# A change to a kernel

A Trainium2 kernel in raw Bass. Each change is traced through the code before it is run; then its result is given, and at the end why.

## The inputs

The reference program's inputs, by name, type and shape:

~~~text
x: float32 [2, 1024, 256]
ctx_1024: float32 [2, 154, 256]
L0_xattn_Wq: float32 [256, 256]
L0_xattn_b_q: float32 [256]
L0_xattn_Wk: float32 [256, 256]
L0_xattn_b_k: float32 [256]
L0_xattn_Wv: float32 [256, 256]
L0_xattn_b_v: float32 [256]
L0_xattn_Wo: float32 [256, 256]
L0_xattn_b_o: float32 [256]
L0_ffn_fast_b: float32 [16, 16]
L0_ffn_w_fc: float32 [1024, 256]
L0_ffn_w_proj: float32 [256, 1024]
L0_ffn_u: float32 [1024, 16]
L0_ffn_v: float32 [16, 256]
L0_ffn_gate: float32 []
L1_xattn_wq_w: float32 [256, 256]
L1_xattn_wk_w: float32 [256, 256]
L1_xattn_wv_w: float32 [256, 256]
L1_xattn_dense_w: float32 [256, 256]
L1_xattn_wq_b: float32 [256]
L1_xattn_wk_b: float32 [256]
L1_xattn_wv_b: float32 [256]
L1_xattn_dense_b: float32 [256]
L1_ffn_w_queries: float32 [256, 256]
L1_ffn_keys: float32 [4, 128, 2, 32]
L1_ffn_down_embed: float32 [4096, 256]
L1_ffn_up_embed: float32 [4096, 256]
L1_ffn_w_gate: float32 [512, 256]
L1_ffn_w_up: float32 [512, 256]
L1_ffn_w_down: float32 [256, 512]
L2_xattn_Wq: float32 [256, 256]
L2_xattn_Wk: float32 [256, 256]
L2_xattn_Wv: float32 [256, 256]
L2_xattn_Wo: float32 [256, 256]
L2_ffn_gate_weight: float32 [8, 256]
L2_ffn_w_gate: float32 [8, 128, 256]
L2_ffn_w_up: float32 [8, 128, 256]
L2_ffn_w_down: float32 [8, 256, 128]
L2_ffn_ws_gate: float32 [256, 256]
L2_ffn_ws_up: float32 [256, 256]
L2_ffn_ws_down: float32 [256, 256]
L3_xattn_Wq: float32 [256, 256]
L3_xattn_bq: float32 [256]
L3_xattn_Wk: float32 [256, 256]
L3_xattn_bk: float32 [256]
L3_xattn_Wv: float32 [256, 256]
L3_xattn_bv: float32 [256]
L3_xattn_Wo: float32 [256, 256]
L3_xattn_bo: float32 [256]
L3_ffn_Wg: float32 [256, 8]
L3_ffn_We: float32 [8, 256, 256]
L3_ffn_be: float32 [8, 256]
~~~

## The kernel

This version passes the check below. Parts that the changes do not touch are left out, as marked.

~~~python
from contextlib import ExitStack
import concourse.bass as bass
import numpy as np
from concourse import mybir
FP, BF, U32 = mybir.dt.float32, mybir.dt.bfloat16, mybir.dt.uint32
ALU, ACT, AX = mybir.AluOpType, mybir.ActivationFunctionType, mybir.AxisListType
P = 128
STOP = None
B, T, D = 2, 1024, 256
S = 154
H, DH = 16, 16
KT = D // P
NCH, CH = 4, 512
TI = CH // P
SR = S - P
SP_ = 160
# ... lines 17 to 22 left out
U = SP_ // 16
EXT = T + SP_
TOPC = 6
RING, GRP = 20, 4
NG = PH * TOPK // GRP
Q_PARTS, K_PARTS = (0, 0, 0, 1, 1, 1, 2), (0, 1, 2, 0, 1, 2, 0)
# ... lines 29 to 34 left out
ATTN_PACK = dict(wq=KT * D, wk=KT * D, wv=KT * D, wo=KT * D, bq=2, bk=2, bv=D, bo=D)
# ... lines 36 to 65 left out
def build(nc, io, stop=None):
    phases = schedule()[:stop]
# ... lines 68 to 71 left out
    def next_front(n):
        f = sum(m <= n for m in fronts)
        if f >= len(fronts):
            return None
        m = fronts[f]
        kind, b, _ = phases[n]
        if phases[m][0] == "ffn3" and phases[m - 1][0] == "out3":
            return f if kind == "out3" and b == 1 else None
        return f if n == (fronts[f - 1] if f else 0) else None
    def stack_of(n):
        return n + 1 if n + 1 < len(phases) and phases[n + 1][0] == "attn" else None
# ... lines 83 to 85 left out
    with ctx:
        def sb(name, shape, dt=FP):
            return ctx.enter_context(nc.sbuf_tensor(name, shape, dt))
        def sem(name):
            return ctx.enter_context(nc.semaphore(name))
        x_sb = sb("x_sb", [P, NCH * TI, D])
# ... lines 92 to 97 left out
        AC, AN = columns(ATTN_PACK)
        CC, CN = columns(CORR_PACK)
# ... lines 100 to 103 left out
        KC, KN = columns(CONST_PACK)
# ... lines 105 to 107 left out
        wattn = sb("wattn", [P, max(AN, CN)])
# ... lines 109 to 111 left out
        ringb = sb("ring", [P, RING * 2 * D])
# ... lines 113 to 117 left out
        psum = ctx.enter_context(nc.psum_tensor("psum", [P, 8, 512], FP))
        scrq = nc.dram_tensor("scr_queries", (3, D, CH), BF).ap()
        scrk = nc.dram_tensor("scr_keys", (3, D, B * SP_), BF).ap()
        scr1 = nc.dram_tensor("scr_corr", (4, P, T + 16), FP).ap()
        scr2 = nc.dram_tensor("scr_roll", (32, 2 * T), FP).ap()
        scrv = nc.dram_tensor("scr_v", (B, SP_, D), FP).ap()
# ... lines 124 to 129 left out
        selh = const[:, KC["selh"]].rearrange("p (a m) -> p a m", a=4)
        valid = const[0:1, KC["valid"]]
        def w(name, kt=KT, where=wattn, cols=AC):
            return where[:, cols[name]].rearrange("p (k n) -> p k n", k=kt)
# ... lines 134 to 146 left out
        ld_const, ld_x, ld_ctx, ld_rope = sem("ld_const"), sem("ld_x"), sem("ld_ctx"), sem("ld_rope")
        ld_attn = sem("ld_attn")
        ld_f0, ld_f1, ld_f2, ld_f3 = sem("ld_f0"), sem("ld_f1"), sem("ld_f2"), sem("ld_f3")
        ends = {e: sem(f"end_{e}") for e in ("pe", "act", "dve")}
        ld_late = sem("ld_late")
        fr_var, fr_std, fr_xn, fr_tp, fr_ev = (sem(s) for s in ("fr_var", "fr_std", "fr_xn", "fr_tp", "fr_ev"))
        kv_k, kv_kt, kv_v, kv_z, kv_m, kv_p, kv_wr, kv_rd = (
            sem(s) for s in ("kv_k", "kv_kt", "kv_v", "kv_z", "kv_m", "kv_p", "kv_wr", "kv_rd"))
# ... lines 155 to 162 stand in the diff
        f1_q, f1_qt, f1_sim, f1_tk, f1_g, f1_sg, f1_hm, f1_y, f1_x = (
            sem(s) for s in ("f1_q", "f1_qt", "f1_sim", "f1_tk", "f1_g", "f1_sg", "f1_hm", "f1_y", "f1_x"))
        f1_sc, f1_se, f1_idx, f1_dot, f1_sd, f1_acc = (
            sem(s) for s in ("f1_sc", "f1_se", "f1_idx", "f1_dot", "f1_sd", "f1_acc"))
        gathered = [sem(f"gathered{i}") for i in range(RING // GRP)]
        f2_lg, f2_sc, f2_g, f2_sg, f2_hm, f2_y, f2_x = (
            sem(s) for s in ("f2_lg", "f2_sc", "f2_g", "f2_sg", "f2_hm", "f2_y", "f2_x"))
        f3_lg, f3_ls, f3_ex, f3_gt, f3_gp, f3_gs, f3_b, f3_y, f3_x = (
            sem(s) for s in ("f3_lg", "f3_ls", "f3_ex", "f3_gt", "f3_gp", "f3_gs", "f3_b", "f3_y", "f3_x"))
        k3_k, k3_kt, k3_v, k3_vs, k3_wr, k3_rd, k3_st = (
            sem(s) for s in ("k3_k", "k3_kt", "k3_v", "k3_vs", "k3_wr", "k3_rd", "k3_st"))
        q3_q, q3_s = sem("q3_q"), sem("q3_s")
        co_c, co_s, co_wr, co_rd, co_m = (sem(s) for s in ("co_c", "co_s", "co_wr", "co_rd", "co_m"))
        tp_c, tp_n, tp_e, tp_r, tp_wr, tp_rd = (sem(s) for s in ("tp_c", "tp_n", "tp_e", "tp_r", "tp_wr", "tp_rd"))
        o3_o, o3_s, o3_y, o3_x = (sem(s) for s in ("o3_o", "o3_s", "o3_y", "o3_x"))
        own_dve, own_act, own_pool = sem("own_dve"), sem("own_act"), sem("own_pool")
        stored, end_pool = sem("stored"), sem("end_pool")
        block = ctx.enter_context(nc.Block())
        def normed(f):
            kind, _, c = phases[fronts[f]]
            return xg[c % 3] if kind == "ffn1" else xa
        def enter(eng, me, n):
            if n:
                for e, s in ends.items():
                    if e != me:
                        eng.wait_ge(s, n)
# ... lines 189 to 210 left out
        def A(at, n):
            return bufA[:, at:at + n]
# ... lines 213 to 216 left out
        ot = A(1024, 1024).rearrange("p (g n) -> p g n", g=2)
# ... lines 218 to 259 left out
        ring = ringb[:, :].rearrange("p (s n) -> p s n", s=RING)
# ... lines 261 to 281 left out
        gate3 = A(256, 32)
        gatet = A(512, 512)
        k3t = A(0, 2 * B * SP_).rearrange("p (g n) -> p g n", g=2)
        v3m = A(1024, 512).rearrange("p (b n) -> p b n", b=B)
# ... lines 286 to 293 stand in the diff
        topw, topj, topjf, rsum3 = A(7552, 8), A(7560, 8).bitcast(U32), A(7568, 8), A(7576, 8)
        topm = A(7584, 8)
        rollw, rollt = ringb[:, 0:T], [ringb[:, (1 + z) * T:(2 + z) * T] for z in range(2)]
        def kst(b, g):
# ... lines 298 to 301 left out
        def roll(a):
            return rolls[:, a * (T + SP_):(a + 1) * (T + SP_)]
        @block.tensor
        def _(eng):
            mm = eng.matmul
            def front(f):
                if f is None:
                    return
                eng.wait_ge(fr_xn, TI * (f + 1))
                if f:
                    eng.wait_ge(fr_ev, KT * f)
                if stacks_before(f):
                    eng.wait_ge(sk_p, stacks_before(f))
                for kt in range(KT):
                    for i in range(TI):
                        ins = eng.transpose(psum[:, 6 + kt, i * P:(i + 1) * P], normed(f)[:, i, kt * P:(kt + 1) * P], ident)
                    ins.then_inc(fr_tp, 1)
            def stack(n):
                if n is None:
                    return
                f = front_of[n]
                eng.wait_ge(fr_ev, KT * (f + 1))
                for g in range(2):
                    for kt in range(KT):
                        ins = mm(bank(6 + g), w("wq")[:, kt, g * P:(g + 1) * P], xt[:, kt, :], start=kt == 0, stop=kt == KT - 1)
                ins.then_inc(sk_q, 1)
            def kv(n, layer):
                enter(eng, "pe", n)
# ... lines 330 to 352 left out
            def attn(n, layer, c):
                k, b = instance(n), c // 2
                enter(eng, "pe", n)
                eng.wait_ge(kv_rd, 16 * B * NB * (layer + 1))
# ... lines 357 to 372 left out
                def weigh(G):
                    eng.wait_ge(at_ex, 12 * k + 3 * G + 3)
                    if G:
                        eng.wait_ge(at_ou, 4 * k + G)
                    p = probs[G % 2]
                    mm(bank(5), vrest(b)[:, G, :], p[:, 4, :], start=True, stop=False, skip_group_check=True)
                    for j in range(4):
                        h = 4 * G + j
                        ins = mm(psum[32 * j:32 * j + 32, 5, :], vmain(b)[:, h * 32:h * 32 + 32], p[:, j, :],
                                 start=False, stop=True, skip_group_check=True)
                    ins.then_inc(at_pv, 1)
                for G in range(G4):
                    for a in range(2):
                        if G:
                            eng.wait_ge(at_ex, 12 * k + 3 * (G - 1) + a + 1)
                        for z in range(2):
                            ins = mm(bank(2 * a + z), keys(b)[0:MROW + 1, 4 * G + 2 * a + z, 0:P],
# ... lines 390 to 393 left out
                    for j in range(4):
                        ins = mm(psum[32 * j:32 * j + 32, 4, :], keys(b)[0:MROW + 1, 4 * G + j, P:SP_],
# ... lines 396 to 399 left out
                    if G == 0:
                        front(next_front(n))
                    if G == 1:
                        stack(stack_of(n))
                weigh(G4 - 1)
                eng.wait_ge(at_ou, 4 * (k + 1))
                for i in range(TI):
                    for G in range(G4):
                        ins = eng.transpose(psum[:, i, G * P:(G + 1) * P], oun[:, G, i * P:(i + 1) * P], ident)
                    ins.then_inc(at_tt, 1)
                for i in range(TI):
                    eng.wait_ge(at_on, 4 * k + i + 1)
                    for g in range(2):
                        ins = eng.transpose(psum[:, 4 + g, i * P:(i + 1) * P], onorm[:, i, g * P:(g + 1) * P], ident)
                ins.then_inc(at_tb, 1)
# ... lines 415 to 422 stand in the diff
                eng.wait_ge(tn_w, 1)
                mm(psum[0:RANK, 0, 0:D], f0("fbt")[0:RANK, :], f0("v")[0:RANK, :], start=True, stop=True).then_inc(tn_z, 1)
                eng.wait_ge(tn_zs, 1)
                for m in range(8):
                    if m >= 2:
                        eng.wait_ge(tn_nat, m - 1)
                    mm(psum[:, 1 + m % 2, 0:D], utg[0:RANK, m * P:(m + 1) * P], lowv[0:RANK, :],
                       start=True, stop=True).then_inc(tn_u, 1)
                eng.wait_ge(tn_nat, 10)
                for t in range(8):
                    if t >= 2:
                        eng.wait_ge(tn_ev, t - 1)
                    for z in range(4):
                        if t < 4:
                            kt, m = t // 2, 4 * (t % 2) + z
                            src = fcnat[:, m, kt * P:(kt + 1) * P]
                        else:
                            mo = 4 * (t - 4) + z
                            m, o = mo // 2, mo % 2
                            src = projnat[:, o, m * P:(m + 1) * P]
                        ins = eng.transpose(psum[:, 4 + t % 2, z * P:(z + 1) * P], src, ident)
                    ins.then_inc(tn_tp, 1)
            def ffn0(n, c):
                k, x = instance(n), xt
                enter(eng, "pe", n)
                eng.wait_ge(fr_ev, KT * (front_of[n] + 1))
                for m in range(8):
                    if m >= 4:
                        eng.wait_ge(f0_r, 8 * k + m - 3)
                    for kt in range(KT):
                        ins = mm(bank(m % 4), fc_t[:, kt, m * P:(m + 1) * P], x[:, kt, :], start=kt == 0, stop=kt == KT - 1)
                    ins.then_inc(f0_h, 1)
                front(next_front(n))
                eng.wait_ge(f0_sq, 8 * k + 8)
                for i in range(TI):
                    if i >= 2:
                        eng.wait_ge(f0_x, 4 * k + i - 1)
                    for m in range(8):
                        ins = mm(psum[:, 4 + i % 2, 0:D], hid0[:, m, i * P:(i + 1) * P], proj_t[:, m, :], start=m == 0, stop=m == 7)
                    ins.then_inc(f0_y, 1)
            def ffn1(n, c):
                k, x = instance(n), xt
                enter(eng, "pe", n)
                eng.wait_ge(ld_f1, 16)
                eng.wait_ge(fr_ev, KT * (front_of[n] + 1))
                for p in range(2):
                    for kt in range(KT):
                        ins = mm(bank(p), w1("wq")[:, kt, p * P:(p + 1) * P], x[:, kt, :], start=kt == 0, stop=kt == KT - 1)
                    ins.then_inc(f1_q, 1)
                eng.wait_ge(f1_qt, 2 * k + 2)
                def similarities(i):
                    if i >= 2:
                        eng.wait_ge(f1_tk, 4 * k + i - 1)
                    for p in range(2):
                        ins = mm(bank(2 * (i % 2) + p), q1[:, p, i * P:(i + 1) * P], w1("keys")[:, p, :], start=True, stop=True)
# ... lines 478 to 480 left out
                for m in range(4):
                    if m:
                        eng.wait_ge(f1_hm, 4 * k + m)
                    for r, name in enumerate(("wg", "wu")):
                        for kt in range(KT):
                            ins = mm(bank(4 + r), w1(name)[:, kt, m * P:(m + 1) * P], x[:, kt, :], start=kt == 0, stop=kt == KT - 1)
# ... lines 487 to 500 stand in the diff
                eng.wait_ge(ld_f2, 16)
                eng.wait_ge(fr_ev, KT * (front_of[n] + 1))
                for i in range(TI):
                    for kt in range(KT):
                        ins = mm(psum[:, 5, i * E2:(i + 1) * E2], x[:, kt, i * P:(i + 1) * P], w2("gate")[:, kt, :],
# ... lines 506 to 508 left out
                for m in range(M2):
                    if m >= 2:
                        eng.wait_ge(f2_hm, M2 * k + m - 1)
                    for r in range(2):
                        for kt in range(KT):
                            ins = mm(bank(2 * (m % 2) + r), gu[:, kt, m, r, :], x[:, kt, :], start=kt == 0, stop=kt == KT - 1)
                    ins.then_inc(f2_g, 1)
                front(next_front(n))
                stack(stack_of(n))
                eng.wait_ge(f2_hm, M2 * (k + 1))
                down = w2("down", M2)
                for y in range(TI * 9):
# ... lines 521 to 524 left out
                    for m in ms:
                        ins = mm(psum[:, y % 5, 0:D], hm2[:, m, i * P:(i + 1) * P], down[:, m, :], start=m == ms[0], stop=m == ms[-1])
                    ins.then_inc(f2_y, 1)
            def ffn3(n, c):
                k, x = instance(n), xt
                enter(eng, "pe", n)
                eng.wait_ge(ld_f3, 16)
                eng.wait_ge(fr_ev, KT * (front_of[n] + 1))
                for i in range(TI):
                    for kt in range(KT):
                        ins = mm(psum[:, 5, i * E3:(i + 1) * E3], x[:, kt, i * P:(i + 1) * P], w3("gate")[:, kt, :],
# ... lines 536 to 550 left out
                front(next_front(n))
                eng.wait_ge(f3_gs, k + 1)
                for i in range(TI):
                    ins = mm(psum[:, 4 + i // 2, (i % 2) * D:(i % 2 + 1) * D], gatet[0:E3, i * P:(i + 1) * P],
                             wf[0:E3, F3["be"]], start=True, stop=True)
                ins.then_inc(f3_b, 1)
            def kv3(n):
                enter(eng, "pe", n)
                eng.wait_ge(ld_attn, 16 * 4)
                eng.wait_ge(ld_late, 16)
                for g in range(2):
                    for kt in range(KT):
                        ins = mm(psum[:, g, 0:B * S], w("wk", KT, wattn, CC)[:, kt, g * P:(g + 1) * P], ctxt[:, kt, :],
                                 start=kt == 0, stop=kt == KT - 1)
                ins.then_inc(k3_k, 1)
                for b in range(B):
                    for r, (a, z) in enumerate(((0, P), (P, SP_))):
                        o = psum[0:z - a, 2 + b, r * D:(r + 1) * D]
                        for kt in range(KT):
                            mm(o, ctxr[:, kt, b * SP_ + a:b * SP_ + z], w("wv", KT, wattn, CC)[:, kt, :], start=kt == 0, stop=False)
                        ins = mm(o, valid[:, a:z], wattn[0:1, CC["bv"]], start=False, stop=True)
                ins.then_inc(k3_v, 1)
            def q3(n, c):
                k, x = instance(n), xt
                enter(eng, "pe", n)
                eng.wait_ge(fr_ev, KT * (front_of[n] + 1))
                for g in range(2):
                    for kt in range(KT):
                        ins = mm(bank(g), w("wq", KT, wattn, CC)[:, kt, g * P:(g + 1) * P], x[:, kt, :], start=kt == 0, stop=kt == KT - 1)
                ins.then_inc(q3_q, 1)
                front(next_front(n))
            def corr(n, b):
                enter(eng, "pe", n)
                for g in range(2):
                    for N in range(2):
                        for u in range(U):
# ... lines 587 to 597 stand in the diff
                enter(eng, "pe", n)
                eng.wait_ge(tp_rd, 16 * 4)
                for g in range(2):
                    for N in range(2):
                        for u in range(U):
                            at = SP_ - 16 * u + N * 512
                            ins = mm(bank(2 * g + N), vst(b, g)[:, u, :], roll(2 * b + g)[:, at:at + 512],
                                     start=u == 0, stop=u == U - 1)
                        ins.then_inc(o3_o, 1)
                front(next_front(n))
                eng.wait_ge(o3_s, 4 * b + 4)
                for i in range(8):
                    if i >= 2:
                        eng.wait_ge(o3_x, 8 * b + i - 1)
                    for g in range(2):
                        mm(psum[:, 4 + i % 2, 0:D], ot3[:, g, i * P:(i + 1) * P], w("wo", KT, wattn, CC)[:, g, :],
                           start=g == 0, stop=False)
                    mm(psum[:, 4 + i % 2, 0:D], valid[:, 0:P], wattn[0:1, CC["bo"]], start=False, stop=True).then_inc(o3_y, 1)
# ... lines 616 to 622 stand in the diff
        def _(eng):
            act = eng.activation
            own = Own(eng, own_act)
            def front(f):
                if f is None:
                    return
                for kt in range(KT):
                    eng.wait_ge(fr_tp, KT * f + kt + 1)
                    act(xt[:, kt, :], bank(6 + kt), ACT.Copy).then_inc(fr_ev, 1)
            def stack(n):
                if n is None or phases[n][1] == 2:
                    return
                eng.wait_ge(sk_q, instance(n) + 1)
                for g in range(2):
                    act(qf[:, g, :], bank(6 + g), ACT.Identity, bias=bqs[:, g:g + 1], scale=0.25).then_inc(sk_f, 1)
                    act(qparts[:, 0, g, :], bank(6 + g), ACT.Identity, bias=bqs[:, g:g + 1], scale=0.25).then_inc(sk_f, 1)
# ... lines 639 to 645 left out
            def deviation(f):
                if f is None:
                    return
                kind, layer, c = phases[fronts[f]]
                if (kind, layer) == ("attn", 2):
                    gather_steps(gather.rest(c))
                if kind == "ffn1" and c >= 3:
# ... lines 653 to 655 left out
            def kv(n, layer):
                enter(eng, "act", n)
# ... lines 658 to 660 left out
                for g in range(2):
                    act(kts[:, g, :, 0:S], psum[:, g, 0:B * S].rearrange("p (b s) -> p b s", b=B), ACT.Identity,
                        bias=wattn[:, AC["bk"].start + g:AC["bk"].start + g + 1]).then_inc(kv_kt, 1)
# ... lines 664 to 670 left out
            def attn(n, layer, c):
                k = instance(n)
                enter(eng, "act", n)
                gather_steps(gather.take(STEPS["attn"][0]))
# ... lines 675 to 678 left out
                def unload(G):
                    eng.wait_ge(at_pv, 4 * k + G + 1)
                    act(oun[:, G, :], bank(5), ACT.Copy).then_inc(at_ou, 1)
# ... lines 682 to 703 left out
                gather_steps(gather.take(STEPS["attn"][3]))
                eng.wait_ge(at_tb, k + 1)
                for g in range(2):
                    act(ot[:, g, :], bank(4 + g), ACT.Copy).then_inc(at_ot, 1)
                gather_steps(gather.take(STEPS["attn"][4]))
                gather_steps(gather.take(STEPS["attn"][5]))
            def tern(n):
                enter(eng, "act", n)
# ... lines 712 to 722 left out
            def ffn0(n, c):
                k = instance(n)
                enter(eng, "act", n)
                deviation(next_front(n))
# ... lines 727 to 729 left out
                front(next_front(n))
            def ffn1(n, c):
                k = instance(n)
                enter(eng, "act", n)
                deviation(next_front(n))
# ... lines 735 to 738 left out
                for m in range(4):
                    eng.wait_ge(f1_g, 4 * k + m + 1)
                    act(sg1[:, m % 2, :], bank(4), ACT.Silu).then_inc(f1_sg, 1)
# ... lines 742 to 750 stand in the diff
                gather.named += TI * NG
                gather_steps(gather.take(STEPS["ffn1"][5]))
            def ffn2(n, c):
                k = instance(n)
                enter(eng, "act", n)
                deviation(next_front(n))
# ... lines 757 to 767 left out
                front(next_front(n))
                stack(stack_of(n))
                for _ in range(TI):
                    gather_steps(gather.take(STEPS["ffn2"][2]))
            def ffn3(n, c):
                k = instance(n)
                enter(eng, "act", n)
                deviation(next_front(n))
# ... lines 776 to 779 left out
                front(next_front(n))
            def kv3(n):
                enter(eng, "act", n)
                eng.wait_ge(k3_k, 1)
                for g in range(2):
                    for b in range(B):
                        act(k3t[:, g, b * SP_:b * SP_ + S], psum[:, g, b * S:(b + 1) * S], ACT.Identity,
                            bias=wattn[:, CC["bk"].start + g:CC["bk"].start + g + 1]).then_inc(k3_kt, 1)
                eng.wait_ge(k3_v, 1)
                for b in range(B):
                    act(v3m[:, b, :], psum[:, 2 + b, 0:D], ACT.Copy).then_inc(k3_vs, 1)
                    act(v3r[0:32, b, :], psum[0:32, 2 + b, D:2 * D], ACT.Copy).then_inc(k3_vs, 1)
            def q3(n, c):
                k = instance(n)
                enter(eng, "act", n)
                deviation(next_front(n))
                eng.wait_ge(q3_q, k + 1)
                at = (c % 2) * CH
                for g in range(2):
                    bias = wattn[:, CC["bq"].start + g:CC["bq"].start + g + 1]
                    act(qx[:, g, at:at + CH], bank(g), ACT.Identity, bias=bias)
                    if c % 2 == 0:
                        act(qx[:, g, T:EXT], psum[:, g, 0:SP_], ACT.Identity, bias=bias)
# ... lines 803 to 808 stand in the diff
                    act(c1[g][:, T:T + 16], psum[:, 2 * g, 0:16], ACT.Copy).then_inc(co_s, 1)
            def top(n):
                enter(eng, "act", n)
                eng.wait_ge(tp_n, 1)
                act(topw[0:32, 0:8], topw[0:32, 0:8], ACT.Exp).then_inc(tp_e, 1)
            def out3(n, b):
                enter(eng, "act", n)
                deviation(next_front(n))
                for g in range(2):
                    for N in range(2):
                        eng.wait_ge(o3_o, 4 * b + 2 * g + N + 1)
                        act(ot3[:, g, N * 512:(N + 1) * 512], bank(2 * g + N), ACT.Copy).then_inc(o3_s, 1)
                front(next_front(n))
            for n, (kind, layer, c) in enumerate(phases):
                {"kv": lambda: kv(n, layer), "attn": lambda: attn(n, layer, c), "tern": lambda: tern(n),
                 "ffn0": lambda: ffn0(n, c), "ffn1": lambda: ffn1(n, c), "ffn2": lambda: ffn2(n, c), "ffn3": lambda: ffn3(n, c),
                 "kv3": lambda: kv3(n), "q3": lambda: q3(n, c), "corr": lambda: corr(n, layer), "top": lambda: top(n),
                 "out3": lambda: out3(n, layer)}[kind]()
                leave(eng, "act")
                gather_steps(gather.take(STEPS[kind][-1] if kind in STEPS else 0))
        @block.vector
        def _(eng):
# ... lines 831 to 835 left out
            def accumulate():
                g = len(added)
                c, i, base, s = g // (TI * NG), g // NG % TI, GRP * (g % (RING // GRP)), g % 4
                x, at = x_sb[:, c * TI + i, :], g % (TI * NG) * GRP
# ... lines 840 to 843 left out
                for j in range(GRP):
                    ins = stt(x, ring[:, base + j, D:2 * D], ew[:, s, j:j + 1], x, ALU.mult, ALU.add)
# ... lines 846 to 866 left out
            def front(f):
                if f is None:
                    return
                kind, layer, c = phases[fronts[f]]
                if (kind, layer) == ("attn", 2):
                    gather_all(c)
                if kind == "ffn1":
                    gather_all(c - 3)
                for i in range(TI):
                    own.mark(eng.bn_stats(stats[:, i, :], x_sb[:, c * TI + i, :]))
                own.wait()
                for i in range(TI):
                    own.mark(eng.bn_aggr(mv[:, i, :], stats[:, i, :]))
                own.wait()
                ts(vare[:, :], mv[:, :, 1], EPS, None, ALU.add).then_inc(fr_var, 1)
                eng.wait_ge(fr_std, f + 1)
                own.link(eng.reciprocal(rstd[:, :], stdev[:, :]))
                if f:
                    eng.wait_ge(fr_tp, KT * f)
                for i in range(TI):
                    ts(normed(f)[:, i, :], x_sb[:, c * TI + i, :], mv[:, i, 0:1], rstd[:, i:i + 1], ALU.subtract, ALU.mult)\
                        .then_inc(fr_xn, 1)
# ... lines 889 to 894 left out
            def stack(n):
                if n is None:
                    return
                k, (_, layer, c) = instance(n), phases[n]
                if layer == 2:
                    eng.wait_ge(sk_q, k + 1)
                    at = (c % 2) * CH
                    cos, sin = rope[:, at:at + CH], rope[:, T + at:T + at + CH]
                    for g in range(2):
                        own.mark(stt(qf[:, g, :], bank(6 + g), 0.25, cos, ALU.mult, ALU.mult))
                        own.link(eng.stream_shuffle(qsw, bank(6 + g), SWAP))
                        own.link(stt(qsw, qsw, 0.25, sin, ALU.mult, ALU.mult))
                        own.link(tt(qf[:, g, :], qf[:, g, :], qsw, ALU.add))
                    own.link(eng.tensor_copy(qparts[:, 0], qf))
                else:
                    eng.wait_ge(sk_f, 4 * (k + 1))
                split(qf, [qparts[:, z] for z in range(3)]).then_inc(sk_p, 1)
            def kv(n, layer):
# ... lines 913 to 924 left out
                if layer == 2:
# ... lines 926 to 932 left out
                    own.link(tt(kts, kts, ksw, ALU.add))
                own.link(eng.tensor_copy(kparts[:, 0], kts))
                split(kts, [kparts[:, z] for z in range(3)]).then_inc(kv_p, 1)
                stack(stack_of(n))
                eng.wait_ge(kv_v, layer + 1)
                eng.wait_ge(kv_z, 1)
                for b in range(B):
# ... lines 940 to 946 left out
            def attn(n, layer, c):
                k = instance(n)
                enter(eng, "dve", n)
                for u, (i, h0, h1) in enumerate(MAX_UNITS):
# ... lines 951 to 960 left out
                    if u == 5:
                        gather_steps(gather.take(STEPS["attn"][0]))
                front(next_front(n))
                gather_steps(gather.take(STEPS["attn"][1]))
                stack(stack_of(n))
                gather_steps(gather.take(STEPS["attn"][2]))
                for i in range(TI):
                    eng.wait_ge(at_tt, 4 * k + i + 1)
                    sums_and_values = psum[:, i, :].rearrange("p (h n) -> p h n", h=H)
                    own.link(eng.reciprocal(oden[:, i, :], sums_and_values[:, :, DH]))
                    tt(onorm[:, i, :].rearrange("p (h d) -> p h d", h=H), sums_and_values[:, :, 0:DH],
                       cast(oden[:, i, :].unsqueeze(2), [P, H, DH]), ALU.mult).then_inc(at_on, 1)
# ... lines 973 to 978 stand in the diff
                gather_steps(gather.take(STEPS["attn"][5]))
            def tern(n):
                enter(eng, "dve", n)
                eng.wait_ge(ld_f0, 16)
                ts(utg[0:RANK, :], utg[0:RANK, :], f0("gate")[0:RANK, :], None, ALU.mult).then_inc(tn_w, 1)
                own.mark(eng.tensor_reduce(absum[:, 0:8], fcnat, AX.X, ALU.add, apply_absolute_value=True))
                own.link(eng.tensor_reduce(absum[:, 8:10], projnat, AX.X, ALU.add, apply_absolute_value=True))
# ... lines 986 to 989 left out
                for r in range(10):
# ... lines 991 to 993 left out
                    if r < 8:
                        own.link(tt(nat, tplus[:, 0:n_], tminus[:, 0:n_], ALU.subtract))
                        eng.wait_ge(tn_u, r + 1)
                        tt(nat, nat, psum[:, 1 + r % 2, 0:D], ALU.add).then_inc(tn_nat, 1)
# ... lines 998 to 1000 left out
            def ffn0(n, c):
                k = instance(n)
                enter(eng, "dve", n)
                front(next_front(n))
# ... lines 1005 to 1010 left out
            def ffn1(n, c):
                k = instance(n)
                enter(eng, "dve", n)
                front(next_front(n))
# ... lines 1015 to 1033 left out
                own.link(tt(sums, cast(topv[:, 0].unsqueeze(3), [P, R, 8, 8]), cast(topv[:, 1].unsqueeze(2), [P, R, 8, 8]), ALU.add))
                for r in range(R):
                    own.mark(eng.max(best[:, r, :], sums[:, r].rearrange("p i j -> p (i j)")))
                own.wait()
                ex = ex1.rearrange("p (r k) -> p r k", r=R)
                tt(ex, best, cast(best[:, :, 0:1], [P, R, 8]), ALU.subtract).then_inc(f1_sc, 1)
# ... lines 1040 to 1045 stand in the diff
                for z in range(2):
                    own.mark(eng.tensor_copy(psidef[z], pside[z]))
                own.wait()
                for z in range(2):
# ... lines 1050 to 1058 left out
                own.link(stt(rowf, pick[0], float(NKEY), pick[1], ALU.mult, ALU.add))
# ... lines 1060 to 1062 left out
                own.link(eng.reduce_sum(esum, ex, AX.X))
                own.link(eng.reciprocal(erec, esum))
                tt(prob[c % 3][:, :].rearrange("p (r k) -> p r k", r=R), ex, cast(erec.unsqueeze(2), [P, R, 8]), ALU.mult).then_inc(f1_idx, 1)
                for i in range(TI):
# ... lines 1067 to 1073 stand in the diff
                k = instance(n)
                enter(eng, "dve", n)
                front(next_front(n))
                gather_steps(gather.take(STEPS["ffn2"][0]))
                eng.wait_ge(f2_sc, k + 1)
                best_two(sc2, tv2, ti2, tf2)
                own.link(tt(s2[0], tv2[:, :, 0], tv2[:, :, 1], ALU.add))
                own.link(ts(s2[1], s2[0], 1e-20, None, ALU.add))
# ... lines 1082 to 1088 left out
                stack(stack_of(n))
                for y in range(TI * 9):
# ... lines 1091 to 1094 left out
                    src = psum[:, y % 5, 0:D]
                    ins = add_x(c, i, src) if e == 8 else stt(
                        x_sb[:, c * TI + i, :], src, comb2[0][:, i, e:e + 1], x_sb[:, c * TI + i, :], ALU.mult, ALU.add)
# ... lines 1098 to 1100 left out
            def best_two(src, tv, ti, tf):
                for i in range(TI):
                    own.mark(eng.max(tv[:, i, :], src[:, i * 8:(i + 1) * 8]))
                own.wait()
                for i in range(TI):
                    own.mark(eng.max_index(ti[:, i, :], tv[:, i, :], src[:, i * 8:(i + 1) * 8]))
# ... lines 1107 to 1118 left out
            def ffn3(n, c):
# ... lines 1120 to 1133 left out
                own.link(tt(s3[2], tv3[:, :, 0], tv3[:, :, 1], ALU.add))
# ... lines 1135 to 1137 left out
                for y in range(TI * 4):
# ... lines 1139 to 1142 left out
                    for r in range(2):
                        e = 2 * (y % 4) + r
                        ins = stt(x_sb[:, c * TI + i, :], psum[:, y % 4, r * D:(r + 1) * D], comb3[0][:, i, e:e + 1],
                                  x_sb[:, c * TI + i, :], ALU.mult, ALU.add)
# ... lines 1147 to 1153 left out
            def kv3(n):
                enter(eng, "dve", n)
                for g in range(2):
                    for b in range(B):
                        own.mark(eng.memset(k3t[:, g, b * SP_ + S:(b + 1) * SP_], 0.0))
                own.wait()
                eng.wait_ge(k3_kt, 4)
                shape = [P, U, 8, 16]
                mask = cast(mask8.unsqueeze(1).unsqueeze(3), shape)
                for b in range(B):
                    for g in range(2):
                        src = k3t[:, g, b * SP_:(b + 1) * SP_].rearrange("p (u s) -> p u s", u=U)
                        tt(kst(b, g).rearrange("p u (h s) -> p u h s", h=8), cast(src.unsqueeze(2), shape), mask, ALU.mult)
                eng.wait_ge(k3_rd, 16 * 32)
                for b in range(B):
                    for g in range(2):
                        tt(vst(b, g).rearrange("p u (h d) -> p u h d", h=8), cast(v3s[:, 2 * b + g].unsqueeze(2), shape), mask, ALU.mult)
# ... lines 1171 to 1177 stand in the diff
                tt(topw[r, :], topm[r, :], cast(topm[r, 0:1], [32, 8]), ALU.subtract).then_inc(tp_n, 1)
                own.wait()
                own.link(eng.tensor_copy(topjf[r, :], topj[r, :]))
                own.link(ts(topjf[r, :], topjf[r, :], -1.0, float(T), ALU.mult, ALU.add))
                own.link(ts(topm[r, :], topjf[r, :], float(T), float(T), ALU.is_ge, ALU.mult))
                own.link(tt(topjf[r, :], topjf[r, :], topm[r, :], ALU.subtract))
                eng.wait_ge(tp_e, 1)
                own.link(eng.reduce_sum(rsum3[r, 0:1], topw[r, 0:TOPC], AX.X))
                own.link(eng.reciprocal(rsum3[r, 1:2], rsum3[r, 0:1]))
                own.link(ts(topw[r, :], topw[r, :], rsum3[r, 1:2], None, ALU.mult))
                for k in range(TOPC):
                    out = rollw if k == 0 else rollt[k % 2]
                    own.link(ts(out[r, :], iota[r, :], topjf[r, k:k + 1], topw[r, k:k + 1], ALU.is_equal, ALU.mult))
                    if k:
                        own.link(tt(rollw[r, :], rollw[r, :], out[r, :], ALU.add))
                eng.sem_inc(tp_r, 1)
            def out3(n, b):
                enter(eng, "dve", n)
                front(next_front(n))
# ... lines 1197 to 1199 left out
            def q3(n):
                enter(eng, "dve", n)
                front(next_front(n))
            for n, (kind, layer, c) in enumerate(phases):
                {"kv": lambda: kv(n, layer), "attn": lambda: attn(n, layer, c), "tern": lambda: tern(n),
                 "ffn0": lambda: ffn0(n, c), "ffn1": lambda: ffn1(n, c), "ffn2": lambda: ffn2(n, c), "ffn3": lambda: ffn3(n, c),
                 "kv3": lambda: kv3(n), "q3": lambda: q3(n), "corr": lambda: enter(eng, "dve", n), "top": lambda: top(n),
                 "out3": lambda: out3(n, layer)}[kind]()
                leave(eng, "dve")
                gather_steps(gather.take(STEPS[kind][-1] if kind in STEPS else 0))
        @block.gpsimd
        def _(eng):
            own = Own(eng, own_pool)
            for b in range(B):
                own.mark(eng.memset(vmain(b).rearrange("p (h n) -> p h n", h=H)[:, :, DH:32], 1.0))
                own.mark(eng.memset(vrest(b), 0.0))
            own.wait()
            for b in range(B):
# ... lines 1218 to 1223 stand in the diff
                    eng.wait_ge(f1_idx, 2 * (c + 1))
                if g >= RING // GRP:
                    eng.wait_ge(f1_acc, g - RING // GRP + 1)
                for j in range(GRP):
# ... lines 1228 to 1230 left out
            for g in range(sum(p[0] == "ffn1" for p in phases) * TI * NG):
# ... lines 1232 to 1234 left out
        def _(eng):
            loads = {}
            def load(dst, src, s):
                loads[s.name] = (s, loads.get(s.name, (s, 0))[1] + 16)
                eng.dma_start(dst, src).then_inc(s, 16)
            def last(kind, layer):
                ns = [n for n, p in enumerate(phases) if p[0] == kind and p[1] == layer]
# ... lines 1242 to 1245 left out
            def stack(n):
                if n is None:
                    return
                k = instance(n)
                eng.wait_ge(sk_p, k + 1)
                eng.dma_start(scrq.rearrange("z (g p) n -> p (z g) n", p=P),
                              qparts.rearrange("p z g n -> p (z g) n")).then_inc(sk_wr, 16)
                eng.wait_ge(sk_wr, 16 * (k + 1))
                if k:
                    eng.wait_ge(at_s2, 12 * k)
                for z in range(NB):
                    eng.dma_start(queries[z * DH:(z + 1) * DH], scrq[Q_PARTS[z]].rearrange("(h d) n -> d h n", d=DH))\
                        .then_inc(sk_rd, 16)
            load(x_sb[:, :, :], io["x"].rearrange("(i p) d -> p i d", p=P), ld_x)
            load(const[:, :], io["const"], ld_const)
            load(ctxt[:, :, :].rearrange("p k n -> p (k n)"), io["ctxt"], ld_ctx)
            load(wattn[:, 0:AN], io["attn0"], ld_attn)
            load(raw0, io["ffn0"], ld_f0)
            load(rope[:, :], io["rope"], ld_rope)
            for n, (kind, layer, c) in enumerate(phases):
                if kind == "kv":
                    enter(eng, "sp", n)
# ... lines 1268 to 1272 left out
                    for z in range(NB):
                        for b in range(B):
                            src = scrk[K_PARTS[z]].rearrange("(h d) (b s) -> b d h s", d=DH, b=B)[b]
                            eng.dma_start(keys(b)[z * DH:(z + 1) * DH], src).then_inc(kv_rd, 16)
                if kind == "attn":
# ... lines 1278 to 1280 left out
                stack(stack_of(n))
                if kind == "kv3":
                    enter(eng, "sp", n)
                    eng.wait_ge(k3_vs, 4)
                    for b in range(B):
# ... lines 1286 to 1288 left out
                    for b in range(B):
                        for g in range(2):
                            src = scrv[b].rearrange("(u s) (a h d) -> a h s u d", s=16, a=2, d=DH)[g]
                            for h in range(8):
                                eng.dma_start(v3s[h * 16:(h + 1) * 16, 2 * b + g], src[h]).then_inc(k3_rd, 16)
                if kind == "corr":
                    for g in range(2):
                        a = 2 * layer + g
                        eng.wait_ge(co_s, 4 * layer + 2 * g + 2)
                        eng.dma_start(scr1[a], c1[g]).then_inc(co_wr, 16)
                    for g in range(2):
# ... lines 1300 to 1306 stand in the diff
                        eng.dma_start(scr2[:, z * T:(z + 1) * T], rollw[0:32, :]).then_inc(tp_wr, 16)
                    eng.wait_ge(tp_wr, 32)
                    for a in range(4):
                        src = bass.AP(scr2.tensor, 8 * a * 2 * T + T - SP_ - 15, [[2 * T, 8], [1, 16], [1, T + SP_]])
                        eng.dma_start(roll(a), src).then_inc(tp_rd, 16)
                if kind == "ffn3" or (stop is not None and n == len(phases) - 1):
                    eng.wait_ge(ends["dve"], n + 1)
                    for q in ([c] if kind == "ffn3" else range(NCH)):
                        eng.dma_start(io["out"].rearrange("(i p) d -> p i d", p=P)[:, q * TI:(q + 1) * TI, :],
                                      x_sb[:, q * TI:(q + 1) * TI, :]).then_inc(stored, 16)
                if kind == "attn" and n == last("attn", layer):
                    after(n)
                    if layer < 2:
                        load(wattn[:, 0:AN], io[f"attn{layer + 1}"], ld_attn)
                    else:
                        load(wattn[:, 0:CN], io["corr"], ld_attn)
                if n == last("attn", 2):
# ... lines 1324 to 1351 left out
def constants():
    p = np.arange(P)
    selh = np.zeros((P, 4, 32), np.float32)
# ... lines 1355 to 1359 left out
    valid = on_all((token < S).astype(np.float32))
    const = packed(CONST_PACK, ident=np.eye(P, dtype=np.float32), mask8=mask8, padrow=padrow,
                   iota8=on_all(np.arange(8, dtype=np.float32)), selh=selh,
                   valid=valid)
# ... lines 1364 to 1407 left out
    ins, io = {}, {}
# ... lines 1409 to 1415 left out
~~~

## The check

Each version is built for the chip and then run in the instruction-level simulator with its race detector on. The run must end, and the outputs must be finite and agree with the reference within bounds. A version can fail by a data race, a semaphore race, a deadlock, NaN or inf, wrong values, a read of memory that it has not written, or a refusal by the build. The simulator fills memory that was never written with NaN and refuses most reads of bytes that still belong to an earlier tile. The race detector takes semaphore waits and drains, with what follows from them, as order. Queue order serves between TensorE's matmuls and transposes, except in the row-tile case below; on another engine it does not order a compute instruction's write after an earlier compute instruction's read, whatever the distance. It also counts as data races, when nothing orders them, two engines on one PSUM bank and 32-partition quadrant, reads included; two matmuls from different row tiles of one tiling mode into one bank and quadrant; and two Pool instructions in which different Q7 cores both read or both write the same 16 partitions, the cores being counted from each operand's start partition. A wait on an engine's compute instruction covers its earlier compute instructions. Most reads of SBUF or PSUM bytes last written under another tensor's name are refused, padding included.

## Change 1, to the kernel above

~~~diff
--- before.py
+++ after.py
@@ -155,8 +155,8 @@
         sk_q, sk_f, sk_p, sk_wr, sk_rd = (sem(s) for s in ("sk_q", "sk_f", "sk_p", "sk_wr", "sk_rd"))
         at_p1, at_mx, at_mt, at_mts, at_mr, at_s2, at_ex, at_pv = (
             sem(s) for s in ("at_p1", "at_mx", "at_mt", "at_mts", "at_mr", "at_s2", "at_ex", "at_pv"))
-        at_ou, at_tt, at_on, at_tb, at_ot, at_wo = (
-            sem(s) for s in ("at_ou", "at_tt", "at_on", "at_tb", "at_ot", "at_wo"))
+        at_ou, at_tt, at_on, at_tb, at_ot, at_wo, at_bo = (
+            sem(s) for s in ("at_ou", "at_tt", "at_on", "at_tb", "at_ot", "at_wo", "at_bo"))
         tn_w, tn_z, tn_zs, tn_u, tn_nat, tn_tp, tn_ev = (
             sem(s) for s in ("tn_w", "tn_z", "tn_zs", "tn_u", "tn_nat", "tn_tp", "tn_ev"))
         f0_h, f0_r, f0_sq, f0_y, f0_x = (sem(s) for s in ("f0_h", "f0_r", "f0_sq", "f0_y", "f0_x"))
@@ -286,8 +286,8 @@
         v3r = A(1536, 512).rearrange("p (b n) -> p b n", b=B)
         v3s = A(2048, 4 * U * 16).rearrange("p (a u d) -> p a u d", a=4, u=U)
         qx = A(0, 2 * EXT).rearrange("p (g n) -> p g n", g=2)
-        c1 = [A(2400 + 1040 * g, 1040) for g in range(2)]
-        c2 = [A(4480 + 1024 * g, 1024) for g in range(2)]
+        c1 = [ringb[:, 1040 * g:1040 * (g + 1)] for g in range(2)]
+        c2 = [ringb[:, 2080 + T * a:2080 + T * (a + 1)] for a in range(4)]
         cor = A(6528, T)
         rolls = A(0, 4 * (T + SP_))
         ot3 = A(4736, 2048).rearrange("p (g n) -> p g n", g=2)
@@ -415,8 +415,11 @@
                 eng.wait_ge(at_ot, 2 * (k + 1))
                 for i in range(TI):
                     for g in range(2):
-                        mm(psum[:, i, 0:D], ot[:, g, i * P:(i + 1) * P], w("wo")[:, g, :], start=g == 0, stop=False)
-                    mm(psum[:, i, 0:D], valid[:, 0:P], wattn[0:1, AC["bo"]], start=False, stop=True).then_inc(at_wo, 1)
+                        ins = mm(psum[:, i, 0:D], ot[:, g, i * P:(i + 1) * P], w("wo")[:, g, :],
+                                 start=g == 0, stop=g == 1 and layer != 1)
+                    if layer == 1:
+                        ins = mm(psum[:, i, 0:D], valid[:, 0:P], wattn[0:1, AC["bo"]], start=False, stop=True)
+                    ins.then_inc(at_wo, 1)
             def tern(n):
                 enter(eng, "pe", n)
                 eng.wait_ge(ld_f0, 16)
@@ -487,14 +490,14 @@
                     ins.then_inc(f1_g, 1)
                     if m < 2:
                         similarities(m + 2)
+                front(next_front(n))
+                stack(stack_of(n))
                 eng.wait_ge(f1_tk, 4 * k + 4)
                 eng.wait_ge(f1_hm, 4 * k + 4)
                 for i in range(TI):
                     for m in range(4):
                         ins = mm(psum[:, i, 0:D], hm1[:, m, i * P:(i + 1) * P], w1("wd", 4)[:, m, :], start=m == 0, stop=m == 3)
                     ins.then_inc(f1_y, 1)
-                front(next_front(n))
-                stack(stack_of(n))
             def ffn2(n, c):
                 k, x = instance(n), xt
                 enter(eng, "pe", n)
@@ -587,11 +590,12 @@
                             ins = mm(bank(2 * g + N), kst(b, g)[:, u, :], qx[:, g, 16 * u + N * 512:16 * u + N * 512 + 512],
                                      start=u == 0, stop=u == U - 1)
                     ins.then_inc(co_c, 1)
-                eng.wait_ge(co_rd, 32 * (b + 1))
-                for g in range(2):
-                    a = 2 * b + g
+            def top(n):
+                enter(eng, "pe", n)
+                eng.wait_ge(co_rd, 32 * B)
+                for a in range(2 * B):
                     for N in range(2):
-                        ins = mm(psum[0:32, 4 + N, :], selh[:, a, :], c2[g][:, N * 512:(N + 1) * 512], start=a == 0, stop=a == 3,
+                        ins = mm(psum[0:32, 4 + N, :], selh[:, a, :], c2[a][:, N * 512:(N + 1) * 512], start=a == 0, stop=a == 3,
                                  skip_group_check=True)
                 ins.then_inc(co_m, 1)
             def out3(n, b):
@@ -616,7 +620,7 @@
             for n, (kind, layer, c) in enumerate(phases):
                 {"kv": lambda: kv(n, layer), "attn": lambda: attn(n, layer, c), "tern": lambda: tern(n),
                  "ffn0": lambda: ffn0(n, c), "ffn1": lambda: ffn1(n, c), "ffn2": lambda: ffn2(n, c), "ffn3": lambda: ffn3(n, c),
-                 "kv3": lambda: kv3(n), "q3": lambda: q3(n, c), "corr": lambda: corr(n, layer), "top": lambda: enter(eng, "pe", n),
+                 "kv3": lambda: kv3(n), "q3": lambda: q3(n, c), "corr": lambda: corr(n, layer), "top": lambda: top(n),
                  "out3": lambda: out3(n, layer)}[kind]()
                 leave(eng, "pe")
         @block.scalar
@@ -742,9 +746,9 @@
                     if m == 1:
                         gather_steps(gather.take(STEPS["ffn1"][1]))
                 gather_steps(gather.take(STEPS["ffn1"][2]))
+                front(next_front(n))
                 eng.wait_ge(f1_sc, k + 1)
                 act(ex1[:, :], ex1[:, :], ACT.Exp).then_inc(f1_se, 1)
-                front(next_front(n))
                 stack(stack_of(n))
                 gather_steps(gather.take(STEPS["ffn1"][3]))
                 gather_steps(gather.take(STEPS["ffn1"][4]))
@@ -803,6 +807,8 @@
                 front(next_front(n))
             def corr(n, b):
                 enter(eng, "act", n)
+                if b:
+                    eng.wait_ge(co_wr, 32 * b)
                 for g in range(2):
                     eng.wait_ge(co_c, 2 * b + g + 1)
                     act(c1[g][:, 0:T], psum[:, 2 * g:2 * g + 2, :].rearrange("p a n -> p (a n)"), ACT.Copy).then_inc(co_s, 1)
@@ -973,6 +979,8 @@
                     if i == 1:
                         gather_steps(gather.take(STEPS["attn"][3]))
                 gather_steps(gather.take(STEPS["attn"][4]))
+                if layer == 0:
+                    eng.wait_ge(at_bo, k + 1)
                 for i in range(TI):
                     eng.wait_ge(at_wo, 4 * k + i + 1)
                     own.mark(add_x(c, i, psum[:, i, 0:D]))
@@ -1040,6 +1048,7 @@
                 for r in range(R):
                     own.mark(eng.max_index(pos[:, r * 8:r * 8 + 8], best[:, r, :], sums[:, r].rearrange("p i j -> p (i j)")))
                 own.wait()
+                stack(stack_of(n))
                 gather_steps(gather.take(STEPS["ffn1"][3]))
                 own.mark(ts(pside[0], pos, 3, None, ALU.logical_shift_right))
                 own.link(ts(pside[1], pos, 7, None, ALU.bitwise_and))
@@ -1067,7 +1076,6 @@
                     eng.wait_ge(f1_y, 4 * k + i + 1)
                     own.mark(add_x(c, i, psum[:, i, 0:D]))
                 own.wait()
-                stack(stack_of(n))
                 gather.named += TI * NG
                 gather_steps(gather.take(STEPS["ffn1"][5]))
             def ffn2(n, c):
@@ -1171,7 +1179,7 @@
             def top(n):
                 enter(eng, "dve", n)
                 r = slice(0, 32)
-                eng.wait_ge(co_m, 2)
+                eng.wait_ge(co_m, 1)
                 own.link(eng.tensor_copy(cor[r, :], psum[r, 4:6, :].rearrange("p a n -> p (a n)")))
                 own.link(eng.max(topm[r, :], cor[r, :]))
                 own.mark(eng.max_index(topj[r, :], topm[r, :], cor[r, :]))
@@ -1218,6 +1226,12 @@
                 for j in range(4):
                     ins = eng.memset(vrest(b)[32 * j:32 * j + SR, :, j * 32 + DH:j * 32 + 32], 1.0)
             ins.then_inc(kv_z, 1)
+            for n, (kind, layer, c) in enumerate(phases):
+                if kind == "attn" and layer == 0:
+                    enter(eng, "pool", n)
+                    for t in range(c * TI, (c + 1) * TI):
+                        ins = eng.tensor_tensor(x_sb[:, t, :], x_sb[:, t, :], wattn[:, AC["bo"]], ALU.add)
+                    ins.then_inc(at_bo, 1)
             def fetch(g):
                 c, s, at = g // (TI * NG), g % (RING // GRP), g % (TI * NG) * GRP
                 if at == 0:
@@ -1300,7 +1314,7 @@
                         a = 2 * layer + g
                         eng.wait_ge(co_wr, 16 * 2 * (layer + 1))
                         src = bass.AP(scr1.tensor, a * P * (T + 16), [[16 * (T + 16), 8], [T + 17, 16], [1, T]])
-                        eng.dma_start(c2[g], src).then_inc(co_rd, 16)
+                        eng.dma_start(c2[a], src).then_inc(co_rd, 16)
                 if kind == "top":
                     eng.wait_ge(tp_r, 1)
                     for z in range(2):
~~~

### Trace

1. The diff, in order.
   - New semaphore `at_bo`.
   - `c1` and `c2` move from `bufA` to `ringb`; `c2` grows from two buffers to four.
   - Attention output: the `bo` matmul stays only for layer 1.
   - PE `ffn1`: `front` and `stack` go ahead of the `wd` matmuls.
   - PE: the `selh` matmuls move from `corr` to a new `top`, with one `co_m` increment.
   - ACT `ffn1`: `front` goes ahead of the `f1_sc` wait. ACT `corr` waits `co_wr` for b=1.
   - DVE: waits `at_bo` in layer 0, runs `stack` earlier in `ffn1`, and waits `co_m` at 1.
   - Pool: adds `bo` to `x_sb` in layer 0. SP: writes `c2[a]`.

2. Count of `at_bo`. Pool increments once per layer-0 attention phase, and DVE waits `k + 1`, with k=0 first and k=3 last. The increment sits on the last of four adds, and a wait on it covers the earlier three. Pool adds for phase n need only `ends` at n from pe, act and dve, all reached before phase n. No cycle forms. Pool then goes on to `fetch`, which belongs to the later `ffn1` phases.

3. Does Pool's write of `x_sb` race with DVE? Pool touches tiles `c*TI` to `c*TI+3` in phase n. The front for phase n read that chunk in an earlier phase, so `ends["dve"]` at n covers it. The front run inside phase n belongs to another phase. With attention over chunks 0 to 3, it reads chunk c+1; after chunk 3 it is for a later kind. DVE's `add_x` on chunk c comes after `eng.wait_ge(at_bo, k + 1)`. The loads of `x` and `attn0` were consumed before those ends: PE used `wq` in the stack, and DVE used `x_sb` in the front. Ordered.

4. Is `wattn` overwritten under Pool's read? The `attn1` load follows `after(n)`, whose body is left out. DVE's end for the phase lies behind `at_bo`, so any wait on that end covers Pool. Operands are SBUF fp32 [128, 256], all starting at partition 0. That is legal for GpSimd, which may not touch PSUM, and each core keeps its own 16 partitions across the adds.

5. Are the bias bytes right on all partitions? The old matmul used row 0 only. The host packing of `bo` is left out. `valid` is also used as `const[0:1, ...]` and is packed through `on_all(...)`, so row operands are replicated there. Nothing printed shows `bo` otherwise.

6. Layer 2 now gets no bias. Is that a value fault? In `stack`, layer 2 computes `stt(qf[:, g, :], bank(6 + g), 0.25, cos, ...)` with no `bqs`, while ACT's biased path returns for layer 2. Layer 2's projections thus carry no query bias. A bias-free layer with a zero `bo` fits this. The host data that would settle it is left out. The flags fit: layers 0 and 2 stop at g=1, layer 1 stops on the bias matmul.

7. Ring extents. `ringb` has 20*2*256 = 10240 columns. `c1` takes 0 to 2080, and `c2` takes 2080 to 6176, in bounds. `rollw` takes 0 to 1024, `rollt` 1024 to 3072; they overlap `c1` and `c2[0]`. DVE writes them after `co_m` = 1. That follows PE's reads of `c2` and PE's wait on `co_rd`; SP issued those DMAs after `co_wr`, which covers the DMA reads of `c1`. Closed.

8. Does ACT in corr 1 overwrite `c1` under corr 0's store? `eng.wait_ge(co_wr, 32 * b)` is 32, and corr 0 issues two stores of 16. Later `co_wr` increments follow ACT's own corr 1 copies, so they cannot meet this wait. All four `c2` buffers are separate, and each is written after `co_wr` reaches 32 or 64. Earlier gather uses of the ring ended by layer 2's `gather_all`; ACT's `enter` orders them. The placement of `kst` and `vst` is left out, so an overlap there cannot be tested.

9. Counts in `top`. `co_rd` gets 16*2*2 = 64, and PE waits `32 * B` = 64. Matmuls run a=0..3 into banks 4 and 5 on partitions 0 to 31; start at a=0, stop at a=3. `co_m` goes to 1 and DVE waits 1, then reads `psum[r, 4:6, :]`. PE's `enter` puts this after every earlier ACT and DVE access. `rolls` and `ot3` in `bufA` no longer share with `c1` or `c2`, so nothing new meets there.

10. `ffn1`: does ACT's front overwrite `xt` while PE still reads it? PE's transposes now come after the m loop, which holds the last `x[:, kt, :]` reads; `wd` reads `hm1`. TensorE matmuls complete in program order, as the Trainium skill's TensorE page states, so `fr_tp` covers those reads. Banks 6 and 7 are apart from similarities (0 to 3), gate and up (4 and 5) and `wd` (0 to 3).

11. Can the new order lock? DVE at `stack` waits `sk_q` in layer 2; PE's stack waits `fr_ev`; ACT's front waits `fr_tp`; PE's front waits `fr_xn` and old `sk_p`. DVE's front runs at the start of `ffn1`, with `deviation` on ACT at its start. PE's m=3 waits `f1_hm` 4k+3, whose products on DVE are in left-out lines; ACT's and DVE's `STEPS["ffn1"][3]` both follow `stack`, which places those products before. Had ACT still waited `f1_sc` first, DVE would already have raised it before `stack`. For layers 0 and 1, DVE would wait `sk_f` from ACT's stack, which needs only `f1_sc`. No cycle.

12. DVE's early `stack` writes `qf` and `qparts` while `hm1`, `pos` and `ex1` are live. Their addresses are left out. The stack already runs in mid phase in `attn` and in `ffn2`, before its output loop, which favours dedicated space without proving it. `own.wait()` stands just before, so `pos` is complete. SP's `queries` DMA still waits `sk_p`, `sk_wr` and `at_s2`. PE's next transposes into banks 6 and 7 wait `sk_p`.

13. Weighing. No printed line yields a failure. Remaining doubts are the unseen aliases of the ring and the stack buffers, and host data for `bo`. The riskiest new access is Pool's in-place add on `x_sb`; `enter(eng, "pool", n)` closes it before and `eng.wait_ge(at_bo, k + 1)` after. The forecast is a pass.

Verdict before the run: it passes the check (chance of passing: 75 in 100).

### Result

The version passed the check.

## Why change 1 passed

A near version failed with a data race:

~~~text
RaceCondition: Single-core race (core 0)
WRITE(ring) without proper synchronization with prior op READ(ring) that updates co_wr to 16, but this WRITE only waited on co_wr >= 0. The prior op is SDMA packets on HWDGE queue of SP (qSPDynamicHW) engines 0,1,2,3,4,5,6,7,8,9,10,11,12,13,14,15 (#202 on engine 0).
Prior Instruction I-13764 :  SP DMACopy wait:S[co_s]>=2 out=[dt.float32@scr_corr_set:[[1040, 128], [1, 1040]]] in=[dt.float32@ring_set:[[10240, 128], [1, 1040]]] queue=qSPDynamicHW mode=Copy oob_is_err=True cce_op=AluOpType.bypass single_packet=False ant_dge_precooked=True  update:S[co_wr]+=16
[cut]
~~~

From that version to this one:

~~~diff
--- before.py
+++ after.py
@@ -808,4 +808,6 @@
             def corr(n, b):
                 enter(eng, "act", n)
+                if b:
+                    eng.wait_ge(co_wr, 32 * b)
                 for g in range(2):
                     eng.wait_ge(co_c, 2 * b + g + 1)
~~~

The easiest break is `c1`, which stays two buffers while corr runs twice. Corr 1's ACT copies rewrite the buffers that corr 0's stores `eng.dma_start(scr1[a], c1[g])` read.

Before the change, `eng.wait_ge(co_rd, 32 * (b + 1))` stood in PE's `corr`. PE's end of corr 0 therefore stood behind the reloads, which SP issues only after `co_wr`. ACT's `enter` for corr 1 waits on that end. Moving the wait to `top` removes this chain. In the new version `if b: eng.wait_ge(co_wr, 32 * b)` replaces it: corr 0 has two stores of 16, so 32 means both have been read out.

The near version lacks only that wait. Its message names a store waiting `S[co_s]>=2`, which is a=0, reading 1040 columns of `ring` and raising `co_wr` to 16. The later write had waited only for `co_wr >= 0`. The writer is not printed; it is likely corr 1's ACT copy into `c1[0]`.

The deciding rule is the check's, confirmed by the message: a compute engine's write after an SP DMA's read needs a wait from which that DMA's completion follows. The Trainium skill's DMA page agrees that only the full semaphore count marks completion.

On a chip. No chip run of this version is shown, and a pass in the simulator leaves that open.

The trace in hindsight. The forecast was right. Step 8 decided it: it took the `co_wr` wait at 32, counted two stores of 16, and saw that later increments cannot meet it. It did not say that the moved `co_rd` wait had been the protection.

Step 11 is false in "which needs only `f1_sc`": ACT's `stack` also waits `eng.wait_ge(sk_q, instance(n) + 1)`, and ACT's `front` ahead of it waits `fr_tp`. Neither closes a cycle: PE's `front` and `stack` precede its waits for `f1_tk` and `f1_hm` at 4k+4, and come after only its lower waits on them, at most 4k+2 and 4k+3. The step's remark that the order of `STEPS["ffn1"][3]` "places those products before" does not follow, because the lines that raise `f1_hm` are left out; that the run ended without a deadlock is what supports it.

Steps 5, 6, 8, 11 and 12 rested partly on left-out lines: packing of `bo`, layer 2's bias, `kst`/`vst` placement, the `f1_hm` products and stack addresses. The pass settles these for the simulator and the test's inputs only.

To carry over. When a wait moves from one phase to a later one, list what its phase-end used to imply for other engines; a buffer reused between those phases, and covered by nothing else, then needs a wait from which the completion of the DMA that reads it follows.
